# A change to a kernel

A Trainium2 kernel in Tile for eight cores. Each change is traced through the code before it is run; then its result is given, and at the end why.

## The inputs

From the reference program:

~~~python
kernel_name = 'mk_recurrent_d1_jaxref_r8_8102f9'
~~~

The reference program's inputs, by name, type and shape, before any split over the cores:

~~~text
L0_attn_x: bfloat16 [8, 1024, 128]
L0_attn_W_qk: bfloat16 [128, 1024]
L0_attn_b_qk: bfloat16 [1024]
L0_attn_W_v: bfloat16 [128, 512]
L0_attn_b_v: bfloat16 [512]
L0_attn_W_out: bfloat16 [512, 128]
L0_attn_b_out: bfloat16 [128]
L0_attn_ln_gamma: bfloat16 [128]
L0_attn_ln_beta: bfloat16 [128]
L0_ffn_Wg: bfloat16 [8, 128]
L0_ffn_W1: bfloat16 [8, 256, 128]
L0_ffn_b1: bfloat16 [8, 256]
L0_ffn_W2: bfloat16 [8, 256, 128]
L0_ffn_b2: bfloat16 [8, 256]
L0_ffn_W3: bfloat16 [8, 128, 256]
L0_ffn_b3: bfloat16 [8, 128]
~~~

## The kernel

This version passes the check below. Parts that the changes do not touch are left out, as marked.

~~~python
from concourse import mybir
import concourse.bass as bass
BF = mybir.dt.bfloat16
F32 = mybir.dt.float32
U32 = mybir.dt.uint32
I32 = mybir.dt.int32
AF = mybir.ActivationFunctionType
ALU = mybir.AluOpType
AX = mybir.AxisListType
P = 128
NT = 8
H = 8
NE = 8
CAP = 384
NSLOT = NE * CAP
EPS = 1e-5
SHIFT = 40.0
RS2 = 2 ** -0.5
BURST = 25
# ... lines 20 to 27 stand in the diff
    x = ins["L0_attn_x"]
    V, A, G, T, SP = nc.vector, nc.scalar, nc.gpsimd, nc.tensor, nc.sync
    with tc.sbuf_pool(name="c", bufs=1) as c, tc.sbuf_pool(name="w", bufs=2) as w, \
            tc.tile_pool(name="dr", bufs=1, space=bass.MemoryType.DRAM) as dr, \
            tc.psum_pool(name="ps_s", bufs=2) as ps_s, tc.psum_pool(name="ps_o", bufs=1) as ps_o, \
            tc.psum_pool(name="ps_m", bufs=2) as ps_m:
        y_t = {}
        def mt(shape, dt, name):
# ... lines 36 to 41 stand in the diff
        SP.dma_start(out=x_sb[:, 4:8, :], in_=xv[:, 4:8, :])
        wqk = c.tile([P, 1024], BF, name="wqk")
        SP.dma_start(out=wqk[:], in_=ins["L0_attn_W_qk"][:, :])
        wg_n = c.tile([NE, P], BF, name="wg_n")
        SP.dma_start(out=wg_n[:], in_=ins["L0_ffn_Wg"][:, :])
        bqk = c.tile([4, 256], BF, name="bqk")
        SP.dma_start(out=bqk[:], in_=ins["L0_attn_b_qk"][:].rearrange("(c f) -> c f", c=4))
        wv = c.tile([P, 512], BF, name="wv")
        SP.dma_start(out=wv[:], in_=ins["L0_attn_W_v"][:, :])
        A.preload_act_table(AF.Sqrt)
        ident = c.tile([P, P], BF, name="ident")
        G.memset(ident[:], 0.0)
        G.affine_select(out=ident[:], in_=ident[:], pattern=[[-1, P]], compare_op=ALU.not_equal,
                        fill=1.0, base=0, channel_multiplier=1)
        zer = c.tile([P, 3 * P], BF, name="zer")
        V.memset(zer[:], 0.0)
        epst = c.tile([P, 1], F32, name="epst")
        V.memset(epst[:], EPS)
        xg_d = dr.tile([NSLOT, P], BF, name="xg_d")
        eo_d = dr.tile([NSLOT, P], BF, name="eo_d")
        SP.dma_start(out=xg_d[:, :].rearrange("(p a r) h -> p a (r h)", p=P, a=8),
                     in_=zer[:].unsqueeze(1).to_broadcast([P, 8, 3 * P]))
        w1T = c.tile([P, 1, 2048], BF, name="w1T")
        w2T = c.tile([P, 1, 2048], BF, name="w2T")
        w3T = c.tile([P, 2, 1024], BF, name="w3T")
        SP.dma_start_transpose(out=w1T[:], in_=ins["L0_ffn_W1"][:, :, :].rearrange("e f h -> (e f) h"))
        SP.dma_start_transpose(out=w2T[:], in_=ins["L0_ffn_W2"][:, :, :].rearrange("e f h -> (e f) h"))
        b1n = c.tile([NE, 256], BF, name="b1n")
        SP.dma_start(out=b1n[:], in_=ins["L0_ffn_b1"][:, :])
        b2n = c.tile([NE, 256], BF, name="b2n")
        SP.dma_start(out=b2n[:], in_=ins["L0_ffn_b2"][:, :])
        wo = c.tile([P, 4, P], BF, name="wo")
        SP.dma_start(out=wo[:], in_=ins["L0_attn_W_out"][:, :].rearrange("(c p) h -> p c h", p=P))
        SP.dma_start_transpose(out=w3T[:], in_=ins["L0_ffn_W3"][:, :, :].rearrange("e h f -> (e h) f"))
        bvn = c.tile([4, P], BF, name="bvn")
        SP.dma_start(out=bvn[:], in_=ins["L0_attn_b_v"][:].rearrange("(c f) -> c f", c=4))
        bo = c.tile([1, P], BF, name="bo")
        SP.dma_start(out=bo[:], in_=ins["L0_attn_b_out"][:].rearrange("(o h) -> o h", o=1))
        bet = c.tile([P, P], BF, name="bet")
        SP.dma_start(out=bet[:], in_=ins["L0_attn_ln_beta"][:].rearrange("(o h) -> o h", o=1).broadcast_to([P, P]))
        b3b = c.tile([P, NE * P], BF, name="b3b")
        SP.dma_start(out=b3b[:], in_=ins["L0_ffn_b3"][:, :].rearrange("(o e) h -> o (e h)", o=1).broadcast_to([P, NE * P]))
        gam = c.tile([P, P], BF, name="gam")
        SP.dma_start(out=gam[:], in_=ins["L0_attn_ln_gamma"][:].rearrange("(o h) -> o h", o=1).broadcast_to([P, P]))
        iotaE = c.tile([P, 2, NT, NE], U32, name="iotaE")
        G.iota(iotaE[:], pattern=[[0, 2 * NT], [1, NE]], base=0, channel_multiplier=0)
        eC = c.tile([P, NT, NE], F32, name="eC")
        G.iota(eC[:], pattern=[[0, NT], [CAP, NE]], base=0, channel_multiplier=0, allow_small_or_imprecise_dtypes=True)
        onesP = c.tile([P, P], BF, name="onesP")
        G.memset(onesP[:], 1.0)
        lst = c.tile([P, P], BF, name="lst")
        G.affine_select(out=lst[:], in_=onesP[:], pattern=[[1, P]], compare_op=ALU.is_gt,
                        fill=0.0, base=0, channel_multiplier=-1)
# ... lines 95 to 104 left out
        xn = c.tile([P, NT, P], BF, name="xn")
        xnT = c.tile([P, NT * P], BF, name="xnT")
        xT = c.tile([P, NT * P], BF, name="xT")
        def stats(pr):
            V.bn_stats(out=st[:, 2 * pr:2 * pr + 2, :].rearrange("p a b -> p (a b)"),
                       in_=x_sb[:, 2 * pr:2 * pr + 2, :].rearrange("p t d -> p d t"))
        sd = c.tile([P, NT], F32, name="sd")
        def sdev(hf):
            sl = slice(4 * hf, 4 * hf + 4)
            A.activation(out=sd[:, sl], in_=st[:, sl, 2], func=AF.Sqrt, bias=epst[:], scale=1.0 / P)
        def recip(hf):
            sl = slice(4 * hf, 4 * hf + 4)
            V.reciprocal(out=rstd[:, sl], in_=sd[:, sl])
        units_on = []
        def warm(n, cols=384):
            ps = mt([P, 1, 512], F32, "wm") if units_on else ps_s.tile([P, 2, 512], F32, name="s", tag="s")
            for _ in range(n):
                T.matmul(ps[:, 0, 0:cols], zer[:, 0:P], zer[:, 0:cols], start=True, stop=True)
        def norm_x(eng, t):
            eng.tensor_scalar(out=xn[:, t, :], in0=x_sb[:, t, :], scalar1=st[:, t, 1:2], scalar2=rstd[:, t:t + 1],
                              op0=ALU.subtract, op1=ALU.mult)
        lag = []
        hold = [False]
# ... lines 128 to 132 left out
        def flush():
            while lag:
                lag.pop(0)()
        def trans(dst, srcs, name, evict):
            n = len(srcs)
            tp = mt([P, 512], BF, name)
# ... lines 139 to 141 left out
        qT = [c.tile([P, 1024], BF, name=f"qT{i}") for i in range(4)]
        kT = [c.tile([P, 1024], BF, name=f"kT{i}") for i in range(4)]
        vA = c.tile([P, NT, H, 65], BF, name="vA")
        wqk_v = wqk[:].rearrange("p (c f j) -> p c f j", c=4, j=2)
        bqf = c.tile([P, 2, 4], F32, name="bqf")
        def proj(i, j, hf, eng="v"):
            ps = mt([P, 512], F32, "pj")
            T.matmul(ps[:], wqk_v[:, i, :, j], xnT[:, hf * 512:(hf + 1) * 512], start=True, stop=True)
            dst = (qT if j == 0 else kT)[i][:, hf * 512:(hf + 1) * 512]
            evict_later(lambda: V.tensor_scalar(out=dst, in0=ps[:], scalar1=bqf[:, j, i:i + 1], scalar2=None, op0=ALU.add))
        def proj_v(t):
            ps = mt([P, 512], F32, "pv_")
            T.matmul(ps[:], xnT[:, t * P:(t + 1) * P], wv[:], start=True, stop=True)
            evict_later(lambda: V.tensor_copy(out=vA[:, t, :, 0:64], in_=ps[:].rearrange("p (h d) -> p h d", h=H)))
        units = []
        blks = []
        for (i, t0, nt) in [(0, 0, 4), (0, 4, 4), (1, 0, 4), (1, 4, 4), (2, 0, 4), (3, 0, 4), (2, 4, 4),
                            (3, 4, 2), (3, 6, 2)]:
# ... lines 160 to 164 left out
        NU = len(units)
        s_tiles, p_tiles = {}, {}
        emitted = set()
        def S(u):
            emitted.add(u)
            i, t0, nt, kts, b, _ = units[u]
            Q = nt * P
            s = ps_s.tile([P, 2, 512], F32, name="s", tag="s")
            for k, kt in enumerate(kts):
                for a in range(2):
                    T.matmul(s[:, a, k * Q:(k + 1) * Q], kT[i][a * 64:(a + 1) * 64, kt * P:(kt + 1) * P],
                             qT[i][a * 64:(a + 1) * 64, t0 * P:(t0 + nt) * P], start=True, stop=True)
            s_tiles[u] = s
        def E(u):
            pt = w.tile([P, 2, 512], BF, name="pt", tag="pt", bufs=14)
            A.activation(out=pt[:], in_=s_tiles.pop(u)[:], func=AF.Exp, scale=0.125, bias=-SHIFT)
            p_tiles[u] = pt
        o_tiles = {}
        oT = [c.tile([P, 1024], BF, name=f"oT{i}") for i in range(4)]
        rcall = c.tile([P, 2, 4, NT], F32, name="rcall")
        def PV(u):
# ... lines 186 to 194 left out
            pt = p_tiles.pop(u)
# ... lines 196 to 202 left out
        def onorm(b):
            i, t0, nt, _, _ = blks[b]
            o = o_tiles.pop(b)
            if nt <= 2:
                ov = o[:, 0, 0:2 * nt * 65].rearrange("p (a j d) -> p a j d", a=2, j=nt)
            else:
                ov = o[:, :, 0:nt * 65].rearrange("p a (j d) -> p a j d", j=nt)
            on = w.tile([P, nt, 2, 64], BF, name="on", tag="on")
            rc = rcall[:, :, i, t0:t0 + nt]
            V.reciprocal(out=rc, in_=ov[:, :, :, 64])
            V.tensor_tensor(out=on[:].rearrange("p j a d -> p a j d"), in0=ov[:, :, :, 0:64],
                            in1=rc.unsqueeze(3).to_broadcast([P, 2, nt, 64]), op=ALU.mult)
            on_t[b] = on
        def otrans(b):
            i, t0, nt, _, _ = blks[b]
            on = on_t.pop(b)
            trans(oT[i][:, t0 * P:(t0 + nt) * P], [on[:, j, :, :].rearrange("p a d -> p (a d)") for j in range(nt)], "tpo", "v")
        wgT = c.tile([P, 2 * NE], BF, name="wgT")
        slot = c.tile([P, 2, NT], U32, name="slot")
        w12 = c.tile([P, 2, NT], F32, name="w12")
        gt = {}
        def g_wg(part):
            if part == 0:
                gt["sm"] = c.tile([NE, 1], F32, name="wgs")
                V.tensor_reduce(out=gt["sm"][:], in_=wg_n[:], op=ALU.add, axis=AX.X)
            elif part == 1:
                gt["nm"] = c.tile([NE, 1], F32, name="wgm")
# ... lines 230 to 236 left out
        def biasT():
            tp = mt([P, 512], BF, "tpg")
            bv = bqk[:].rearrange("c (f j) -> c f j", j=2)
            for j in range(2):
                T.transpose(tp[:, 4 * j:4 * j + 4], bv[:, :, j], ident[0:4, 0:4])
            V.tensor_copy(out=bqf[:], in_=tp[:, 0:8].rearrange("p (j c) -> p j c", j=2))
        def g_wgT():
            tp = mt([P, 512], BF, "tpg")
            for j in range(2):
                T.transpose(tp[:, 8 * j:8 + 8 * j], gt["hl"][:, j, :], ident[0:8, 0:8])
            V.tensor_copy(out=wgT[:], in_=tp[:, 0:16])
        def g_logits():
# ... lines 249 to 255 left out
        def g_top():
            m8 = c.tile([P, NT, 8], F32, name="m8")
            for t in range(NT):
                V.max(out=m8[:, t, :], in_=gt["lg"][:, t, :])
            gt["m8"] = m8
        def g_idx():
            i8 = c.tile([P, NT, 8], U32, name="i8")
            gt["i8"] = i8
            for t in range(NT):
                V.max_index(out=i8[:, t, :], in_max=gt["m8"][:, t, :], in_values=gt["lg"][:, t, :])
        def g_mask():
            mk = c.tile([P, 2, NT, NE], BF, name="mk")
            V.tensor_tensor(out=mk[:], in0=iotaE[:], op=ALU.is_equal,
                            in1=gt["i8"][:, :, 0:2].rearrange("p t k -> p k t").unsqueeze(3).to_broadcast([P, 2, NT, NE]))
            gt["mk"] = mk
        def g_sum():
            mk = gt["mk"]
            M = c.tile([P, NT, NE], BF, name="M")
            V.tensor_tensor(out=M[:], in0=mk[:, 0, :, :], in1=mk[:, 1, :, :], op=ALU.add)
            gt["M"] = M
        def g_pos():
            M = gt["M"]
            pp = mt([P, NT, NE], F32, "pp")
            T.matmul(pp[:, :, :], lst[:], M[:, :, :], start=True, stop=False)
            for dd in range(1, NT):
                T.matmul(pp[:, dd:NT, :], onesP[:], M[:, 0:NT - dd, :], start=False, stop=(dd == NT - 1))
            posC = c.tile([P, NT, NE], F32, name="posC")
            V.tensor_tensor(out=posC[:], in0=pp[:], in1=eC[:], op=ALU.add)
            gt["posC"] = posC
        def g_slot1():
            ms = c.tile([P, 2, NT, NE], F32, name="ms")
            V.tensor_tensor(out=ms[:], in0=gt["posC"][:].unsqueeze(1).to_broadcast([P, 2, NT, NE]), in1=gt["mk"][:], op=ALU.mult)
            gt["ms"] = ms
        def g_slot2():
            slf = c.tile([P, 2, NT], F32, name="slf")
            V.tensor_reduce(out=slf[:], in_=gt["ms"][:], op=ALU.add, axis=AX.X)
            V.tensor_copy(out=slot[:], in_=slf[:])
        def pop1():
            if lag:
                lag.pop(0)()
        scat = []
        def g_scatter():
            for t in range(NT):
                for k in range(2):
                    ins_ = G.indirect_dma_start(out=xg_d[:, :], out_offset=bass.IndirectOffsetOnAxis(ap=slot[:, k, t:t + 1], axis=0),
                                                in_=xn[:, t, :], in_offset=None, oob_is_err=False)
                    if scat:
                        tc.declare_no_dep(ins_.ins, group="scat", reason="scatters write disjoint rows")
# ... lines 304 to 309 stand in the diff
            V.tensor_tensor(out=d[:], in0=gt["m8"][:, :, 0], in1=gt["m8"][:, :, 1], op=ALU.subtract)
            V.tensor_tensor(out=d[:], in0=d[:], in1=rstd[:], op=ALU.mult)
            A.activation(out=th[:], in_=d[:], func=AF.Tanh, scale=0.5)
            for k in range(2):
                V.tensor_scalar(out=w12[:, k, :], in0=th[:], scalar1=0.5 - k, scalar2=0.5, op0=ALU.mult, op1=ALU.add)
        bT = c.tile([P, 2, 2, NE], F32, name="bT")
        cst = c.tile([P, P], BF, name="cst")
        G.memset(cst[:], 0.0)
        xgT = c.tile([P, NE, CAP], BF, name="xgT")
        sg, hTs = {}, {}
        def consts():
            tp = mt([P, 512], BF, "tpc")
            for k, bn in enumerate((b1n, b2n)):
                bv = bn[:].rearrange("e (c f) -> e f c", c=2)
                for cc in range(2):
                    o = (k * 2 + cc) * 8
                    T.transpose(tp[:, o:o + 8], bv[:, :, cc], ident[0:8, 0:8])
            T.transpose(tp[:, 32:36], bvn[:], ident[0:4, 0:4])
            V.tensor_copy(out=bT[:].rearrange("p k c e -> p (k c e)"), in_=tp[:, 0:32])
            bvb = c.tile([P, 4], BF, name="bvb")
            V.tensor_copy(out=bvb[:], in_=tp[:, 32:36])
            gt["bvb"] = bvb
        def consts2():
            cp = mt([1, P], F32, "cp")
            for i in range(4):
                T.matmul(cp[:], gt["bvb"][:, i:i + 1], wo[:, i, :], start=(i == 0), stop=False)
            T.matmul(cp[:], onesP[0:1, 0:1], bo[:], start=False, stop=True)
            V.tensor_copy(out=cst[0:1, :], in_=cp[:])
        def xload():
            for q in range(4):
                ld = SP.dma_start_transpose(out=xgT[:, 2 * q:2 * q + 2, :].rearrange("p a b -> p (a b)").unsqueeze(1),
                                            in_=xg_d[2 * q * CAP:(2 * q + 2) * CAP, :])
                for si in scat:
                    tc.add_manual_dep(ld.ins, si.name,
                                      mybir.DependencyInfo(mybir.DependencyClass.Sync, mybir.DependencyReason.DATA), reason="all scattered rows")
        def silu(e):
            g = ps_s.tile([P, 2, 512], F32, name="s", tag="s")
            sg[e] = w.tile([P, 2, CAP], BF, name="sg", tag="sg", bufs=8)
            for fc in range(2):
                T.matmul(g[:, fc, 0:CAP], w1T[:, 0, (2 * e + fc) * P:(2 * e + fc + 1) * P], xgT[:, e, :], start=True, stop=True)
            for fc in range(2):
                A.activation(out=sg[e][:, fc, :], in_=g[:, fc, 0:CAP], func=AF.Silu, bias=bT[:, 0, fc, e:e + 1], scale=1.0)
        def vpair(e):
            hT = hTs[e] = w.tile([P, 2, CAP], BF, name="hT", tag="hT", bufs=8)
            for fc in range(2):
                v = mt([P, CAP], F32, "v")[:]
                n = 2 * e + fc
                T.matmul(v, w2T[:, 0, n * P:(n + 1) * P], xgT[:, e, :], start=True, stop=True)
                V.scalar_tensor_tensor(out=hT[:, fc, :], in0=v, scalar=bT[:, 1, fc, e:e + 1], in1=sg[e][:, fc, :], op0=ALU.add, op1=ALU.mult)
        def eout(e):
            flush()
            eo = mt([P, 3, P], F32, "eo")
            for j in range(3):
                for fc in range(2):
                    T.matmul(eo[:, j, :], hTs[e][:, fc, j * P:(j + 1) * P], w3T[:, fc, e * P:(e + 1) * P], start=(fc == 0), stop=(fc == 1))
            eos = w.tile([P, 3, P], BF, name="eos", tag="eos", bufs=3)
            V.tensor_tensor(out=eos[:], in0=eo[:], in1=b3b[:, e * P:(e + 1) * P].unsqueeze(1).to_broadcast([P, 3, P]), op=ALU.add)
            SP.dma_start(out=eo_d[e * CAP:(e + 1) * CAP, :].rearrange("(j p) h -> p j h", p=P), in_=eos[:])
        G2 = c.tile([P, NT, P], F32, name="G2")
        U2 = c.tile([P, NT, P], F32, name="U2")
        bx = c.tile([P, NT, P], F32, name="bx")
        eg = c.tile([P, NT, 2, P], BF, name="eg")
        mo = c.tile([P, NT, P], F32, name="mo")
        def gather():
            for t in range(NT):
                for k in range(2):
                    G.indirect_dma_start(out=eg[:, t, k, :], out_offset=None, in_=eo_d[:, :],
                                         in_offset=bass.IndirectOffsetOnAxis(ap=slot[:, k, t:t + 1], axis=0), oob_is_err=False)
        def comb(t):
            tm = w.tile([P, P], F32, name="tm", tag="tm")
            V.tensor_scalar(out=tm[:], in0=eg[:, t, 0, :], scalar1=w12[:, 0, t:t + 1], scalar2=None, op0=ALU.mult)
            V.scalar_tensor_tensor(out=mo[:, t, :], in0=eg[:, t, 1, :], scalar=w12[:, 1, t:t + 1], in1=tm[:], op0=ALU.mult, op1=ALU.add)
        gth = c.tile([P, NT, P], F32, name="gth")
        gz = c.tile([P, NT, P], F32, name="gz")
        def z0(t0, nt):
            sl = slice(t0, t0 + nt)
            A.activation(out=gth[:, sl, :], in_=mo[:, sl, :], func=AF.Tanh, scale=0.5)
        def z1(t0, nt, eng):
            sl = slice(t0, t0 + nt)
            eng.tensor_scalar(out=gth[:, sl, :], in0=gth[:, sl, :], scalar1=0.5 * RS2, scalar2=0.5 * RS2, op0=ALU.mult, op1=ALU.add)
        def z2(t0, nt, eng):
            sl = slice(t0, t0 + nt)
            eng.tensor_tensor(out=gz[:, sl, :], in0=gth[:, sl, :], in1=mo[:, sl, :], op=ALU.mult)
        def z3(t0, nt, eng):
            sl = slice(t0, t0 + nt)
            eng.tensor_tensor(out=U2[:, sl, :], in0=gz[:, sl, :], in1=bx[:, sl, :], op=ALU.mult)
        def z4(t0, nt, eng):
            sl = slice(t0, t0 + nt)
            eng.tensor_tensor(out=G2[:, sl, :], in0=gz[:, sl, :], in1=gam[:].unsqueeze(1).to_broadcast([P, nt, P]), op=ALU.mult)
        def z5(t0, nt, eng):
            sl = slice(t0, t0 + nt)
            eng.tensor_tensor(out=U2[:, sl, :], in0=U2[:, sl, :], in1=x_sb[:, sl, :], op=ALU.add)
        def ymm(t0, nt, j, pairs=range(4)):
            if t0 not in y_t:
                y_t[t0] = mt([P, nt, P], F32, "y")
            y = y_t[t0]
            sl = slice((t0 + j) * P, (t0 + j + 1) * P)
            if 0 in pairs:
                T.matmul(y[:, j, :], onesP[:], cst[:], start=(j == 0), stop=False)
            for i in pairs:
# ... lines 410 to 417 stand in the diff
                V.bn_aggr(out=st2[:, 0, 1:3], in_=s6[:])
# ... lines 419 to 428 stand in the diff
            st2, rs2 = gt["o", t0]
            A.activation(out=rs2[:], in_=st2[:, :, 2], func=AF.Sqrt, bias=epst[:], scale=1.0 / P)
        def orecip(t0):
            rs2 = gt["o", t0][1]
            V.reciprocal(out=rs2[:], in_=rs2[:])
# ... lines 434 to 620 stand in the diff
~~~

## The check

Each version is built for the chip and then run in the instruction-level simulator with its race detector on. The run must end, and the outputs must be finite and agree with the reference within bounds. A version can fail by a data race, a semaphore race, a deadlock, NaN or inf, wrong values, a read of memory that it has not written, or a refusal by the build. The simulator fills memory that was never written with NaN and refuses most reads of bytes that still belong to an earlier tile. Tile gives a tile its slot at its first write; tiles of one tag take their slots in the order in which the code first writes them, while other ready work may be reordered; a deadlock over slots is found when the kernel is built.

## Change 1, to the kernel above

~~~diff
--- before.py
+++ after.py
@@ -20,8 +20,7 @@
 def input_shard_spec():
     return {"L0_attn_x": (("core_a", "core_b", "hbm"), None, None)}
 def kernel(tc, ins, outs):
-    with tc.manual_schedule():
-        body(tc, ins, outs)
+    body(tc, ins, outs)
 def body(tc, ins, outs):
     nc = tc.nc
     out = outs[0]
@@ -36,6 +35,9 @@
             while len(lag) >= (1 if y_t else 2):
                 lag.pop(0)()
             return ps_m.tile(shape, dt, name=name, tag="m")
+        bad = c.tile([1, 1], I32, name="bad")
+        region = tc.manual_schedule()
+        region.__enter__()
         x_sb = c.tile([P, NT, P], BF, name="x_sb")
         xv = x[0, :, :].rearrange("(p t) d -> p t d", p=P)
         SP.dma_start(out=x_sb[:, 0:4, :], in_=xv[:, 0:4, :])
@@ -304,6 +306,23 @@
                     ins_ = ins_.ins
                     tc.add_to_no_dep_group("scat", ins_)
                     scat.append(ins_)
+        okt = c.tile([P, 2], F32, name="okt")
+        def check_counts():
+            pm = w.tile([P, NT, NE], F32, name="pm")
+            mx = w.tile([P, 1], F32, name="pmx")
+            V.tensor_tensor(out=pm[:], in0=gt["posC"][:], in1=eC[:], op=ALU.subtract)
+            V.tensor_tensor(out=pm[:], in0=pm[:], in1=gt["M"][:], op=ALU.mult)
+            V.tensor_reduce(out=mx[:], in_=pm[:].rearrange("p t e -> p (t e)"), op=ALU.max, axis=AX.X)
+            V.tensor_scalar(out=okt[:, 0:1], in0=mx[:], scalar1=CAP - 0.5, scalar2=None, op0=ALU.is_lt)
+        okr = c.tile([P, 8 * NT], F32, name="okr")
+        def check_sums(part):
+            rc = rcall[:].rearrange("p a i t -> p (a i t)")
+            if part == 0:
+                V.tensor_scalar(out=okr[:], in0=rc, scalar1=1e25, scalar2=okt[:, 0:1], op0=ALU.is_le, op1=ALU.mult)
+            elif part == 1:
+                V.scalar_tensor_tensor(out=okr[:], in0=rc, scalar=1e-30, in1=okr[:], op0=ALU.is_ge, op1=ALU.mult)
+            else:
+                V.tensor_reduce(out=gt["r", 6][:, 2 * P:2 * P + 1], in_=okr[:], op=ALU.min, axis=AX.X)
         def g_weights():
             d = c.tile([P, NT], F32, name="d")
             th = c.tile([P, NT], F32, name="thw")
@@ -410,8 +429,9 @@
                 T.matmul(y[:, j, :], oT[i][:, sl], wo[:, i, :], start=False, stop=(i == 3 and j == nt - 1))
         def ostat(t0, nt):
             y = y_t[t0]
-            st2 = c.tile([P, nt, 3], F32, name=f"st2_{t0}")
-            rs2 = c.tile([P, nt], F32, name=f"rs2_{t0}")
+            if ("o", t0) not in gt:
+                gt["o", t0] = (c.tile([P, nt, 3], F32, name=f"st2_{t0}"), c.tile([P, nt], F32, name=f"rs2_{t0}"))
+            st2, rs2 = gt["o", t0]
             if nt == 1:
                 s6 = c.tile([P, 6], F32, name=f"s6_{t0}")
                 V.bn_stats(out=s6[:], in_=y[:, 0, :])
@@ -419,10 +439,9 @@
             else:
                 for j in range(0, nt, 2):
                     V.bn_stats(out=st2[:, j:j + 2, :].rearrange("p a b -> p (a b)"), in_=y[:, j:j + 2, :].rearrange("p t d -> p d t"))
-            gt["o", t0] = (st2, rs2)
         def onewton(t0, nt, eng):
             st2, rs2 = gt["o", t0]
-            ve = c.tile([P, nt], F32, name=f"ve2_{t0}")
+            ve = w.tile([P, nt], F32, name="ve2", tag="ve2")
             eng.tensor_scalar(out=ve[:], in0=st2[:, :, 2], scalar1=1.0 / P, scalar2=EPS, op0=ALU.mult, op1=ALU.add)
             rsqrt(rs2[:], ve, nt, V=eng)
         def osqrt(t0):
@@ -434,187 +453,272 @@
         def ofin(t0, nt, j):
             y = y_t[t0]
             st2, rs2 = gt["o", t0]
-            if j == 0:
-                gt["r", t0] = c.tile([P, nt, P], BF, name=f"res{t0}")
+            if ("r", t0) not in gt:
+                gt["pad", t0] = 2 if t0 == 6 else 0
+                gt["r", t0] = c.tile([P, nt * P + gt["pad", t0]], BF, name=f"res{t0}")
             res = gt["r", t0]
             tmp = w.tile([P, P], F32, name="tmp", tag="tmp", bufs=4)
             V.scalar_tensor_tensor(out=tmp[:], in0=y[:, j, :], scalar=st2[:, j, 1:2], in1=G2[:, t0 + j, :], op0=ALU.subtract, op1=ALU.mult)
-            V.scalar_tensor_tensor(out=res[:, j, :], in0=tmp[:], scalar=rs2[:, j:j + 1], in1=U2[:, t0 + j, :], op0=ALU.mult, op1=ALU.add)
+            V.scalar_tensor_tensor(out=res[:, j * P:(j + 1) * P], in0=tmp[:], scalar=rs2[:, j:j + 1], in1=U2[:, t0 + j, :], op0=ALU.mult, op1=ALU.add)
             if j == nt - 1:
                 y_t.pop(t0)
         def osend(t0, nt):
             res = gt["r", t0]
-            every = c.tile([P, 8, nt * P], BF, name=f"every{t0}")
+            if ("e", t0) not in gt:
+                gt["e", t0] = c.tile([P, 8, nt * P + gt["pad", t0]], BF, name=f"every{t0}")
+            every = gt["e", t0]
             with tc.collective(replica_groups=[list(range(8))], shared_outs=[every[:]], sems=1) as cc:
                 (recv,) = cc.sems
-                inc = cc.remote_dma_broadcast_einops(every[:], res[:].rearrange("p a b -> p (a b)"), remote_sem=recv, repeat="R p f -> S p R f")
+                inc = cc.remote_dma_broadcast_einops(every[:], res[:], remote_sem=recv, repeat="R p f -> S p R f")
                 cc.wait_inc(recv, inc, acquire=[every[:]])
-            gt["e", t0] = every
         def ostore(t0, nt):
-            SP.dma_start(out=out[:, :, :].rearrange("r (p t) h -> p r (t h)", p=P)[:, :, t0 * P:(t0 + nt) * P], in_=gt["e", t0][:])
-        xs = [x_sb[:, t, :] for t in range(NT)]
-        xns = [xn[:, t, :] for t in range(NT)]
-        warm(5)
-        raws = [ps_o.tile([P, 2, 1024], BF, name="o", tag="o"), ps_s.tile([P, 2, 1024], BF, name="s", tag="s")]
-        for t in range(4):
-            T.transpose(raws[0][:, 0, t * P:(t + 1) * P], xs[t], ident[:])
-        stats(0)
-        stats(1)
-        sdev(0)
-        A.activation(out=xT[:, 0:512], in_=raws[0][:, 0, 0:512], func=AF.Copy)
-        for t in range(4, 8):
-            T.transpose(raws[1][:, 0, (t - 4) * P:(t - 3) * P], xs[t], ident[:])
-        warm(5, 256)
-        stats(2)
-        recip(0)
-        stats(3)
-        sdev(1)
-        A.preload_act_table(AF.Exp)
-        A.activation(out=xT[:, 512:1024], in_=raws[1][:, 0, 0:512], func=AF.Copy)
-        norm_x(G, 3)
-        for t in range(3):
-            norm_x(V, t)
-        recip(1)
-        norm_x(G, 7)
-        norm_x(G, 6)
-        biasT()
-        g_wg(0)
-        tpn = mt([P, 512], BF, "tpn")
-        for t in range(4):
-            T.transpose(tpn[:, t * P:(t + 1) * P], xns[t], ident[:])
-        V.tensor_copy(out=xnT[:, 0:512], in_=tpn[:])
-        warm(2, 256)
-        norm_x(V, 4)
-        g_wg(1)
-        norm_x(V, 5)
-        g_wg(2)
-        kq = ps_s.tile([P, 2, 512], F32, name="s", tag="s")
-        T.matmul(kq[:, 0, 0:P], wqk_v[:, 0, :, 1], xnT[:, 0:P], start=True, stop=True)
-        q0 = mt([P, 512], F32, "pj")
-        T.matmul(q0[:, 0:256], wqk_v[:, 0, :, 0], xnT[:, 0:256], start=True, stop=True)
-        T.matmul(kq[:, 1, 0:256], wqk_v[:, 0, :, 0], xnT[:, 256:512], start=True, stop=True)
-        A.activation(out=kT[0][:, 0:P], in_=kq[:, 0, 0:P], func=AF.Identity, bias=bqf[:, 1, 0:1], scale=1.0)
-        A.activation(out=qT[0][:, 256:512], in_=kq[:, 1, 0:256], func=AF.Identity, bias=bqf[:, 0, 0:1], scale=1.0)
-        V.tensor_scalar(out=qT[0][:, 0:256], in0=q0[:, 0:256], scalar1=bqf[:, 0, 0:1], scalar2=None, op0=ALU.add)
-        kr = mt([P, 384], F32, "pj")
-        T.matmul(kr[:], wqk_v[:, 0, :, 1], xnT[:, P:512], start=True, stop=True)
-        V.tensor_scalar(out=kT[0][:, P:512], in0=kr[:], scalar1=bqf[:, 1, 0:1], scalar2=None, op0=ALU.add)
-        S(0)
-        g_wgT()
-        tpn = mt([P, 512], BF, "tpn")
-        for t in range(4, 8):
-            T.transpose(tpn[:, (t - 4) * P:(t - 3) * P], xns[t], ident[:])
-        V.tensor_copy(out=xnT[:, 512:1024], in_=tpn[:])
-        G.memset(vA[:, :, :, 64:65], 1.0)
-        F = {}
-        units_on.append(1)
-        def at(u, *fs):
-            F.setdefault(u, []).extend(fs)
-        at(0, lambda: proj(0, 1, 1), lambda: warm(3, 256))
-        at(1, g_logits, lambda: warm(3, 256))
-        at(2, lambda: proj_v(0), g_top, g_idx)
-        at(3, g_mask, lambda: proj_v(1), g_sum)
-        at(4, g_pos, pop1, g_slot1, lambda: proj_v(2), pop1, g_slot2, g_scatter)
-        at(5, lambda: proj(0, 0, 1))
-        for k in range(5):
-            at(6 + k, lambda k=k: proj_v(3 + k))
-        at(11, lambda: proj(1, 1, 0))
-        at(12, lambda: proj(1, 0, 0))
-        at(14, g_weights, consts)
-        at(17, lambda: proj(1, 1, 1))
-        at(20, lambda: proj(1, 0, 1))
-        at(20, xload)
-        def burst():
+            SP.dma_start(out=out[:, :, :].rearrange("r (p t) h -> p r (t h)", p=P)[:, :, t0 * P:(t0 + nt) * P], in_=gt["e", t0][:, :, 0:nt * P])
+        outblk = [(0, 4), (4, 2), (6, 2)]
+        def slow():
+            for t in range(NT):
+                for i in range(4):
+                    on = w.tile([P, 2, 64], BF, name="fon", tag="fon")
+                    for a in range(2):
+                        r = slice(a * 64, (a + 1) * 64)
+                        s = ps_s.tile([P, 2, 512], F32, name="s", tag="s")
+                        for k in range(2):
+                            T.matmul(s[:, k, :], qT[i][r, t * P:(t + 1) * P], kT[i][r, k * 512:(k + 1) * 512], start=True, stop=True)
+                        nb = w.tile([P, 1], F32, name="fnb", tag="fnb")
+                        V.tensor_reduce(out=nb[:], in_=s[:].rearrange("p a b -> p (a b)"), op=ALU.max, axis=AX.X)
+                        V.tensor_scalar(out=nb[:], in0=nb[:], scalar1=-0.125, scalar2=None, op0=ALU.mult)
+                        pe = w.tile([P, 2, 512], BF, name="pt", tag="pt", bufs=14)
+                        A.activation(out=pe[:], in_=s[:], func=AF.Exp, scale=0.125, bias=nb[:])
+                        tp = ps_o.tile([P, 2, 1024], BF, name="o", tag="o")
+                        for k in range(NT):
+                            T.transpose(tp[:, 0, k * P:(k + 1) * P], pe[:].rearrange("p a b -> p (a b)")[:, k * P:(k + 1) * P], ident[:])
+                        pT = w.tile([P, 2, 512], BF, name="pt", tag="pt", bufs=14)
+                        pv = pT[:].rearrange("p a b -> p (a b)")
+                        V.tensor_copy(out=pv, in_=tp[:, 0, :])
+                        o = mt([P, 65], F32, "fo")
+                        for k in range(NT):
+                            T.matmul(o[:], pv[:, k * P:(k + 1) * P], vA[:, k, 2 * i + a, :], start=(k == 0), stop=(k == NT - 1))
+                        rc = w.tile([P, 1], F32, name="frc", tag="frc")
+                        V.reciprocal(out=rc[:], in_=o[:, 64:65])
+                        V.tensor_scalar(out=on[:, a, :], in0=o[:, 0:64], scalar1=rc[:], scalar2=None, op0=ALU.mult)
+                    tq = mt([P, 512], BF, "ftp")
+                    T.transpose(tq[:, 0:P], on[:].rearrange("p a d -> p (a d)"), ident[:])
+                    V.tensor_copy(out=oT[i][:, t * P:(t + 1) * P], in_=tq[:, 0:P])
+            cb = gz[:].rearrange("p t h -> p (t h)")[:, 0:2 * NT * NE].rearrange("p (k t e) -> p k t e", k=2, t=NT)
+            for k in range(2):
+                V.tensor_tensor(out=cb[:, k, :, :], in0=gt["mk"][:, k, :, :], in1=w12[:, k, :].unsqueeze(2).to_broadcast([P, NT, NE]), op=ALU.mult)
+            V.tensor_tensor(out=cb[:, 0, :, :], in0=cb[:, 0, :, :], in1=cb[:, 1, :, :], op=ALU.add)
+            V.memset(mo[:], 0.0)
             for e in range(NE):
-                silu(e)
-                if e == NE - 1:
-                    S(BURST + 1)
-                if e >= 1:
-                    vpair(e - 1)
-            S(BURST + 2)
-            vpair(NE - 1)
-            eout(0)
-            eout(1)
-            return [lambda e=e: eout(e) for e in range(2, NE)]
-        at(22, lambda: proj(2, 1, 0))
-        at(24, lambda: proj(2, 0, 0))
-        at(33, lambda: proj(2, 1, 1))
-        at(34, consts2)
-        at(35, lambda: proj(3, 1, 0))
-        at(37, lambda: proj(3, 0, 0))
-        at(41, lambda: proj(3, 1, 1))
-        at(44, lambda: proj(2, 0, 1))
-        at(52, lambda: proj(3, 0, 1))
-        at(30, lambda: G.tensor_tensor(out=bx[:], in0=xn[:], in1=bet[:].unsqueeze(1).to_broadcast([P, NT, P]), op=ALU.add))
-        at(33, gather)
-        for t in range(4):
-            at(43 + t, lambda t=t: comb(t))
-            at(54 + t, lambda t=t: comb(4 + t))
-        at(48, lambda: z0(0, 4))
-        at(49, lambda: z1(0, 4, V))
-        at(50, lambda: z2(0, 4, V))
-        at(51, lambda: z4(0, 4, V), lambda: z3(0, 4, V))
-        at(52, lambda: z5(0, 4, V))
-        at(57, lambda: z0(4, 2))
-        at(59, lambda: z0(6, 2))
-        for t0 in (4, 6):
-            at(49 + 2 * t0 - (t0 == 6) * 1, lambda t0=t0: [f(t0, 2, G) for f in (z1, z2, z3, z4, z5)])
-        pvs = {}
-        for b, (i, t0, nt, u0, n) in enumerate(blks):
-            for k in range(n):
-                if b < 6:
-                    s_ = [[6, 7, 8, 9, 10, 11, 12, 13], [15, 15, 16, 16, 17, 18, 19, 20],
-                          [22, 22, 22, 23, 23, 24, 24, 25], [29, 30, 31, 32, 33, 34, 35, 35],
-                          [37, 38, 38, 39, 39, 40, 40, 41], [43, 43, 44, 44, 45, 46, 47, 48]][b][k]
-                elif b == len(blks) - 1:
-                    s_ = u0 + k + 1
-                else:
-                    s_ = u0 + (2 if k <= 1 else k + 1)
-                s_ = max(s_, u0 + k + 1)
-                pvs.setdefault(s_, []).append(u0 + k)
-            last = s_
-            if b < len(blks) - 1:
-                at(last, lambda b=b: onorm(b))
-                at(last + 2, lambda b=b: otrans(b))
-        for j in range(4):
-            at(51 + j // 2, lambda j=j: ymm(0, 4, j))
-            at(54 + j, lambda j=j: ofin(0, 4, j))
-        at(53, lambda: ostat(0, 4), lambda: onewton(0, 4, G))
-        at(57, lambda: osend(0, 4))
-        at(61, lambda: ostore(0, 4))
-        at(62, lambda: ymm(4, 2, 0), lambda: ymm(4, 2, 1), lambda: ostat(4, 2), lambda: onewton(4, 2, V))
-        at(63, lambda: ofin(4, 2, 0), lambda: ofin(4, 2, 1), lambda: osend(4, 2))
-        seq = []
-        for u in range(NU):
-            if u + 1 < NU and u + 1 not in emitted and u != BURST:
-                S(u + 1)
-            E(u)
-            for v in pvs.get(u, []):
+                for hf in range(2):
+                    sl = slice(hf * 512, (hf + 1) * 512)
+                    g = ps_s.tile([P, 2, 512], F32, name="s", tag="s")
+                    ge = w.tile([P, 2, 512], BF, name="pt", tag="pt", bufs=14)
+                    h = w.tile([P, 2, 512], BF, name="pt", tag="pt", bufs=14)
+                    for fc in range(2):
+                        n = slice((2 * e + fc) * P, (2 * e + fc + 1) * P)
+                        T.matmul(g[:, fc, :], w1T[:, 0, n], xnT[:, sl], start=True, stop=True)
+                        A.activation(out=ge[:, fc, :], in_=g[:, fc, :], func=AF.Silu, bias=bT[:, 0, fc, e:e + 1], scale=1.0)
+                        v = mt([P, 512], F32, "fv")
+                        T.matmul(v[:], w2T[:, 0, n], xnT[:, sl], start=True, stop=True)
+                        V.scalar_tensor_tensor(out=h[:, fc, :], in0=v[:], scalar=bT[:, 1, fc, e:e + 1], in1=ge[:, fc, :], op0=ALU.add, op1=ALU.mult)
+                    for j in range(4):
+                        t = hf * 4 + j
+                        eo = mt([P, P], F32, "feo")
+                        for fc in range(2):
+                            T.matmul(eo[:], h[:, fc, j * P:(j + 1) * P], w3T[:, fc, e * P:(e + 1) * P], start=(fc == 0), stop=(fc == 1))
+                        tm = w.tile([P, P], F32, name="tm", tag="tm")
+                        V.tensor_tensor(out=tm[:], in0=eo[:], in1=b3b[:, e * P:(e + 1) * P], op=ALU.add)
+                        V.scalar_tensor_tensor(out=mo[:, t, :], in0=tm[:], scalar=cb[:, 0, t, e:e + 1], in1=mo[:, t, :], op0=ALU.mult, op1=ALU.add)
+            z0(0, NT)
+            for z in (z1, z2, z3, z4, z5):
+                z(0, NT, V)
+            for (t0, nt) in outblk:
+                for j in range(nt):
+                    ymm(t0, nt, j)
+                ostat(t0, nt)
+                onewton(t0, nt, V)
+                for j in range(nt):
+                    ofin(t0, nt, j)
+                osend(t0, nt)
+                ostore(t0, nt)
+        def fast():
+            xs = [x_sb[:, t, :] for t in range(NT)]
+            xns = [xn[:, t, :] for t in range(NT)]
+            warm(5)
+            raws = [ps_o.tile([P, 2, 1024], BF, name="o", tag="o"), ps_s.tile([P, 2, 1024], BF, name="s", tag="s")]
+            for t in range(4):
+                T.transpose(raws[0][:, 0, t * P:(t + 1) * P], xs[t], ident[:])
+            stats(0)
+            stats(1)
+            sdev(0)
+            A.activation(out=xT[:, 0:512], in_=raws[0][:, 0, 0:512], func=AF.Copy)
+            for t in range(4, 8):
+                T.transpose(raws[1][:, 0, (t - 4) * P:(t - 3) * P], xs[t], ident[:])
+            warm(5, 256)
+            stats(2)
+            recip(0)
+            stats(3)
+            sdev(1)
+            A.preload_act_table(AF.Exp)
+            A.activation(out=xT[:, 512:1024], in_=raws[1][:, 0, 0:512], func=AF.Copy)
+            norm_x(G, 3)
+            for t in range(3):
+                norm_x(V, t)
+            recip(1)
+            norm_x(G, 7)
+            norm_x(G, 6)
+            biasT()
+            g_wg(0)
+            tpn = mt([P, 512], BF, "tpn")
+            for t in range(4):
+                T.transpose(tpn[:, t * P:(t + 1) * P], xns[t], ident[:])
+            V.tensor_copy(out=xnT[:, 0:512], in_=tpn[:])
+            warm(2, 256)
+            norm_x(V, 4)
+            g_wg(1)
+            norm_x(V, 5)
+            g_wg(2)
+            kq = ps_s.tile([P, 2, 512], F32, name="s", tag="s")
+            T.matmul(kq[:, 0, 0:P], wqk_v[:, 0, :, 1], xnT[:, 0:P], start=True, stop=True)
+            q0 = mt([P, 512], F32, "pj")
+            T.matmul(q0[:, 0:256], wqk_v[:, 0, :, 0], xnT[:, 0:256], start=True, stop=True)
+            T.matmul(kq[:, 1, 0:256], wqk_v[:, 0, :, 0], xnT[:, 256:512], start=True, stop=True)
+            A.activation(out=kT[0][:, 0:P], in_=kq[:, 0, 0:P], func=AF.Identity, bias=bqf[:, 1, 0:1], scale=1.0)
+            A.activation(out=qT[0][:, 256:512], in_=kq[:, 1, 0:256], func=AF.Identity, bias=bqf[:, 0, 0:1], scale=1.0)
+            V.tensor_scalar(out=qT[0][:, 0:256], in0=q0[:, 0:256], scalar1=bqf[:, 0, 0:1], scalar2=None, op0=ALU.add)
+            kr = mt([P, 384], F32, "pj")
+            T.matmul(kr[:], wqk_v[:, 0, :, 1], xnT[:, P:512], start=True, stop=True)
+            V.tensor_scalar(out=kT[0][:, P:512], in0=kr[:], scalar1=bqf[:, 1, 0:1], scalar2=None, op0=ALU.add)
+            S(0)
+            g_wgT()
+            tpn = mt([P, 512], BF, "tpn")
+            for t in range(4, 8):
+                T.transpose(tpn[:, (t - 4) * P:(t - 3) * P], xns[t], ident[:])
+            V.tensor_copy(out=xnT[:, 512:1024], in_=tpn[:])
+            G.memset(vA[:, :, :, 64:65], 1.0)
+            F = {}
+            units_on.append(1)
+            def at(u, *fs):
+                F.setdefault(u, []).extend(fs)
+            at(0, lambda: proj(0, 1, 1), lambda: warm(3, 256))
+            at(1, g_logits, lambda: warm(3, 256))
+            at(2, lambda: proj_v(0), g_top, g_idx)
+            at(3, g_mask, lambda: proj_v(1), g_sum)
+            at(4, g_pos, pop1, g_slot1, lambda: proj_v(2), pop1, g_slot2, g_scatter)
+            at(5, lambda: proj(0, 0, 1))
+            for k in range(5):
+                at(6 + k, lambda k=k: proj_v(3 + k))
+            at(11, lambda: proj(1, 1, 0))
+            at(12, lambda: proj(1, 0, 0))
+            at(14, g_weights, consts)
+            at(17, lambda: proj(1, 1, 1))
+            at(20, lambda: proj(1, 0, 1))
+            at(20, xload)
+            def burst():
+                for e in range(NE):
+                    silu(e)
+                    if e == NE - 1:
+                        S(BURST + 1)
+                    if e >= 1:
+                        vpair(e - 1)
+                S(BURST + 2)
+                vpair(NE - 1)
+                eout(0)
+                eout(1)
+                return [lambda e=e: eout(e) for e in range(2, NE)]
+            at(22, lambda: proj(2, 1, 0))
+            at(24, lambda: proj(2, 0, 0))
+            at(33, lambda: proj(2, 1, 1))
+            at(34, consts2)
+            at(35, lambda: proj(3, 1, 0))
+            at(37, lambda: proj(3, 0, 0))
+            at(41, lambda: proj(3, 1, 1))
+            at(44, lambda: proj(2, 0, 1))
+            at(52, lambda: proj(3, 0, 1))
+            at(36, check_counts)
+            at(30, lambda: G.tensor_tensor(out=bx[:], in0=xn[:], in1=bet[:].unsqueeze(1).to_broadcast([P, NT, P]), op=ALU.add))
+            at(33, gather)
+            for t in range(4):
+                at(43 + t, lambda t=t: comb(t))
+                at(54 + t, lambda t=t: comb(4 + t))
+            at(48, lambda: z0(0, 4))
+            at(49, lambda: z1(0, 4, V))
+            at(50, lambda: z2(0, 4, V))
+            at(51, lambda: z4(0, 4, V), lambda: z3(0, 4, V))
+            at(52, lambda: z5(0, 4, V))
+            at(57, lambda: z0(4, 2))
+            at(59, lambda: z0(6, 2))
+            for t0 in (4, 6):
+                at(49 + 2 * t0 - (t0 == 6) * 1, lambda t0=t0: [f(t0, 2, G) for f in (z1, z2, z3, z4, z5)])
+            pvs = {}
+            for b, (i, t0, nt, u0, n) in enumerate(blks):
+                for k in range(n):
+                    if b < 6:
+                        s_ = [[6, 7, 8, 9, 10, 11, 12, 13], [15, 15, 16, 16, 17, 18, 19, 20],
+                              [22, 22, 22, 23, 23, 24, 24, 25], [29, 30, 31, 32, 33, 34, 35, 35],
+                              [37, 38, 38, 39, 39, 40, 40, 41], [43, 43, 44, 44, 45, 46, 47, 48]][b][k]
+                    elif b == len(blks) - 1:
+                        s_ = u0 + k + 1
+                    else:
+                        s_ = u0 + (2 if k <= 1 else k + 1)
+                    s_ = max(s_, u0 + k + 1)
+                    pvs.setdefault(s_, []).append(u0 + k)
+                last = s_
+                if b < len(blks) - 1:
+                    at(last, lambda b=b: onorm(b))
+                    at(last + 2, lambda b=b: otrans(b))
+            for j in range(4):
+                at(51 + j // 2, lambda j=j: ymm(0, 4, j))
+                at(54 + j, lambda j=j: ofin(0, 4, j))
+            at(53, lambda: ostat(0, 4), lambda: onewton(0, 4, G))
+            at(57, lambda: osend(0, 4))
+            at(61, lambda: ostore(0, 4))
+            at(62, lambda: ymm(4, 2, 0), lambda: ymm(4, 2, 1), lambda: ostat(4, 2), lambda: onewton(4, 2, V))
+            at(63, lambda: ofin(4, 2, 0), lambda: ofin(4, 2, 1), lambda: osend(4, 2))
+            seq = []
+            for u in range(NU):
+                if u + 1 < NU and u + 1 not in emitted and u != BURST:
+                    S(u + 1)
+                E(u)
+                for v in pvs.get(u, []):
+                    PV(v)
+                hold[0] = u < 58
+                flush()
+                for f in F.get(u, []):
+                    f()
+                if u == BURST:
+                    flush()
+                    hold[0] = False
+                    seq = burst()
+                elif seq:
+                    seq.pop(0)()
+            A.preload_act_table(AF.Sqrt)
+            for v in pvs.get(NU, []):
                 PV(v)
-            hold[0] = u < 58
-            flush()
-            for f in F.get(u, []):
-                f()
-            if u == BURST:
-                flush()
-                hold[0] = False
-                seq = burst()
-            elif seq:
-                seq.pop(0)()
-        A.preload_act_table(AF.Sqrt)
-        for v in pvs.get(NU, []):
-            PV(v)
-        for j in range(2):
-            ymm(6, 2, j, range(3))
-        onorm(len(blks) - 1)
-        otrans(len(blks) - 1)
-        for j in range(2):
-            ymm(6, 2, j, range(3, 4))
-        ostat(6, 2)
-        osqrt(6)
-        orecip(6)
-        ofin(6, 2, 0)
-        ofin(6, 2, 1)
-        osend(6, 2)
-        ostore(4, 2)
-        ostore(6, 2)
+            for j in range(2):
+                ymm(6, 2, j, range(3))
+            onorm(len(blks) - 1)
+            check_sums(0)
+            otrans(len(blks) - 1)
+            check_sums(1)
+            for j in range(2):
+                ymm(6, 2, j, range(3, 4))
+            ostat(6, 2)
+            osqrt(6)
+            orecip(6)
+            ofin(6, 2, 0)
+            check_sums(2)
+            ofin(6, 2, 1)
+            osend(6, 2)
+            ostore(4, 2)
+            ostore(6, 2)
+            okm = c.tile([P, 1], BF, name="okm")
+            V.tensor_reduce(out=okm[:], in_=gt["e", 6][:, :, 2 * P], op=ALU.min, axis=AX.X)
+            fp = mt([1, 1], F32, "fp")
+            T.matmul(fp[:], okm[:], onesP[:, 0:1], start=True, stop=True)
+            V.tensor_scalar(out=bad[:], in0=fp[:], scalar1=P - 0.5, scalar2=None, op0=ALU.is_lt)
+        fast()
+        region.__exit__(None, None, None)
+        flag = nc.values_load(bad[0:1, 0:1], min_val=0, max_val=1)
+        with tc.If(flag != 0):
+            slow()
~~~

### Trace

1. The hunks in order.
   - `kernel` now calls `body(tc, ins, outs)` without the wrapping `tc.manual_schedule()`.
   - `bad` ([1, 1] I32, pool `c`) is new. `region` is entered by hand before `x_sb`.
   - New after the scatter: `okt` [P, 2], `check_counts` (`pm`, `pmx` in `w`), `okr` [P, 64] and `check_sums`.
   - `ostat` creates `st2`/`rs2` once per `t0`. `ve` moves from `c` to `w`, tag `ve2`.
   - `ofin` makes `res` two-dimensional, with 2 pad columns for `t0 == 6`. `every` gets the same pad. `osend` sends `res[:]`; `ostore` reads columns 0 to nt*P.
   - `slow` is new and uses tags `s`, `o`, `m`, `pt`, `fon`, `fnb`, `frc`, `tm`.
   - The old main text becomes `fast`, with `check_counts` at 36, three `check_sums` calls and a tail that forms `bad`.
   - The region closes, `values_load` reads `bad`, and an `If` holds `slow()`.

2. Region: does any instruction lose its order? Every instruction of `fast` and of the preamble from `SP.dma_start(out=x_sb[:, 0:4, :], ...)` on lies between `__enter__` and `__exit__`. Above `region.__enter__()` the printed addition only makes a tile, which gets its slot at its first write, inside the region. `values_load` follows the write of `bad`, a dependency on the tile. This closes.

3. `check_counts`: `posC` and `M` are set by `g_pos` and `g_sum` (units 4 and 3), and unit 36 follows. `posC - eC` recovers the rank, multiplied by `M` to keep chosen experts. The maximum over [P, 64] is compared with 383.5, and `okt[:, 0:1]` gets 1 or 0. Only column 0 is written; the sole reader is `scalar2=okt[:, 0:1]`. All operands are SBUF on VectorE. This closes.

4. `check_sums(0)` reads all of `rcall`, [P, 2, 4, 8], 64 numbers per partition. Are all written? The block list covers i=0 with t 0-3 and 4-7, i=1 likewise, i=2 likewise, and i=3 with 0-3, 4-5, 6-7. Each `onorm` writes `rcall[:, :, i, t0:t0 + nt]` for both halves. The last `onorm` precedes `check_sums(0)`. The limits 1e-30 and 1e25 fit fp32, and normal sums near e^-40 times 1024 give reciprocals near 1e14, inside the band. This closes.

5. `check_sums(2)` writes `gt["r", 6][:, 2 * P:2 * P + 1]`. `ofin(6, 2, 0)` ran one line earlier and made that tile. The operation is a minimum, so bf16 holds the 0 or 1 exactly; no sum is rounded.

6. Which bytes of `res6` are written before `osend(6, 2)`? The shape is `[P, nt * P + gt["pad", t0]]` = [128, 258].
   - `ofin(6, 2, 0)`: columns 0 to 127.
   - `check_sums(2)`: column 256 only, since `2 * P:2 * P + 1` is one element.
   - `ofin(6, 2, 1)`: columns 128 to 255.

   Column 257 has no writer. `res6` is a fresh name in pool `c` with one slot; no memset touches it.

7. Who reads column 257? `cc.remote_dma_broadcast_einops(every[:], res[:], ...)` names the whole tile, so the source covers all 258 columns: 516 bytes per partition, the last 2 never written. The simulator fills those with NaN. If the read is let through, the copy carries it to `every6[:, r, 257]` for each r of 8. Does it go further? `ostore` reads `[:, :, 0:nt * P]` = 0:256, and `okm` reduces `gt["e", 6][:, :, 2 * P]`, column 256. So outputs and the flag do not take the NaN, but the broadcast itself reads memory that was never written. For `t0` 0 and 4 the pad is 0 and every column is written.

8. Tail of `fast`: `okm` is the minimum over 8 cores per partition, from `every6` after `cc.wait_inc(..., acquire=[every[:]])`. `T.matmul(fp[:], okm[:], onesP[:, 0:1], start=True, stop=True)` contracts 128 partitions into a [1, 1] PSUM value. With all ones it is 128, and `is_lt` 127.5 gives 0. VectorE reads one PSUM input and writes SBUF I32; legal. `fp` shares tag `m` with two slots: `y_t[6]` was popped by `ofin(6, 2, 1)`, so slots are free.

9. Can cores differ on the branch? Each core's flag comes from the same eight broadcast columns, so all cores enter `slow` or none does. The three collectives in `slow` would then be met by all. Whether the builder takes a collective inside `If` is not shown.

10. `slow` as built: can slots deadlock? One `s` tile is consumed by the reduce and the Exp before the next but one. `tp` (tag `o`, one slot) is copied into `pT` before the next first write. In the expert loop, `g` lives across one `fv` tile of another tag, and `ge`, `h` use two of 14 `pt` slots. `feo` is read by `tm` at once. In the output loop one `y` holds an `m` slot until `ofin` pops it. No tile waits on a later tile of its own tag. The widths fit banks: `s` is 2 banks with each matmul 512 fp32 in one, and `o` is 65 fp32. This closes.

11. `ve2`: two slots, used by `onewton(0, 4, G)` and `onewton(4, 2, V)` in `fast`, then three times in `slow`. The body of `rsqrt` is left out; the argument is still a tile. `st2` and `rs2` are reused by key, and in `fast` each is made at the first `ostat`. `slow` rewrites them only after the fast stores, through tracked dependencies.

12. Space: `every6` grows by 32 bytes per partition, `res6` by 4, `okr` is 256, `pm` 512 over two slots, `fon` 512. Growth is small.

13. Weighing. The arithmetic, the branch and the slots close. One fault stands: column 257 of `res6` is in the source of the last broadcast and nobody writes it. It is met on every schedule, in `fast`, before the final stores. A simulator that only inspects outputs would let it by, since no reader of `every6` takes column 257, and that is the one way to a pass; the check names a read of unwritten memory as a failure. Since the value read is the NaN fill, the report could also name a NaN on the way. The unseen treatment of a collective inside `If` ranks below. The forecast is a refused read of never-written memory at `osend(6, 2)`, with real doubt whether a DMA source is examined.

Verdict before the run: it reads memory that it has not written, or goes out of bounds (chance of passing: 42 in 100).

### Result

The version read memory that it had not written, or went out of bounds.

~~~text
concourse.bass_interp.WorkerFailure: Worker process crashed during simulation: 1 (exit code 1), 2 (exit code 1), 3 (exit code 1), 4 (exit code 1), 6 (exit code 1), 7 (exit code 1), 8 (exit code 1)
Worker 1 raised RuntimeError: Attempt to read data for sbuf tensor res6_1823 (id: 207) accessed memory that's partially uninitialized
(The other workers' errors are in this exception's `raised`, and on stderr.)
~~~

## Trying a fix

Steps 6 and 7 already found it: `res6_1823` is the tile `res6`, whose column 257 nobody writes, and the broadcast in `osend(6, 2)` reads it on every core, hence "partially uninitialized". The repair here writes that column before the send; filling the pad at creation keeps the even width.

~~~diff
--- before.py
+++ after.py
@@ -457,4 +457,6 @@
                 gt["pad", t0] = 2 if t0 == 6 else 0
                 gt["r", t0] = c.tile([P, nt * P + gt["pad", t0]], BF, name=f"res{t0}")
+                if gt["pad", t0]:
+                    V.memset(gt["r", t0][:, nt * P:nt * P + gt["pad", t0]], 1.0)
             res = gt["r", t0]
             tmp = w.tile([P, P], F32, name="tmp", tag="tmp", bufs=4)
~~~

The memset writes columns 256 and 257 inside `ofin(6, 2, 0)`, and `check_sums(2)` then overwrites column 256 on the same engine, so all 258 columns are written before the send. `slow` finds the tile already made and keeps both columns. No tile is added. The remaining risk is a second fault behind the first: the values load, the `If`, or the three collectives inside it, which no run has yet reached. Chance of passing: 77 in 100.

The patched version passed the check.

The run confirms that writing the pad ends the refused read; the patched version was not run on a chip. This is a cure: all 258 columns of the source now have a writer, and the change is kept whole. It gives up no part and adds one small VectorE write inside `ofin(6, 2, 0)`, where the tile is made. The pass does not show that the arm with `slow()` executed, since that needs `flag != 0`.

## Why change 1 failed

A send reads every byte that its source names, whether or not a receiver uses it. That a never-written byte in such a source fails the version comes from the check's text and the result. Before the change `res` was exactly `nt` blocks of 128 columns, and the `ofin` calls wrote them all.

On a chip the outputs would not suffer: `ostore` reads columns `0:nt * P` and `okm` reads column `2 * P`, so the stray value in `every6` is never used. No chip was run.

The trace in hindsight. The forecast was right. Step 6 decided it by counting the writers of `res6` column by column, and step 7 found the read and followed column 257 to its end. The result settles the doubt in step 13 "whether a DMA source is examined": a read of `res6` was refused, and this source is its only read in the printed code. Step 8's tail is not reached by the failure; the patched version passes with it. That the version builds answers the doubt of step 9, whether the builder takes a collective inside `If`; step 11 still rests on the unseen body of `rsqrt`. Step 11 is loose where it says that `slow` rewrites `st2` and `rs2` "only after the fast stores": the tracked dependencies on those tiles reach their readers in `ofin`, not the DMAs of `ostore`. Nothing in the result turns on that.

To carry over. When a tile is widened to carry an extra value and is then sent whole, count the written columns against its full width: a pad of two columns with a one-column write leaves one unwritten.
